# A change to a kernel

A Trainium2 kernel in raw Bass. Each change is traced through the code before it is run; then its result is given, and at the end why.

## The inputs

The reference program's inputs, by name, type and shape:

~~~text
L0_attn_hidden_states: float32 [2, 2048, 256]
L0_attn_wq: float32 [256, 1024]
L0_attn_wk: float32 [256, 1024]
L0_attn_wv: float32 [256, 1024]
L0_attn_wo: float32 [1024, 256]
L0_attn_rel_bias: float32 [32, 16]
L0_ffn_gate_w: float32 [8, 256]
L0_ffn_gate_b: float32 [8]
L0_ffn_expert_w: float32 [8, 256, 256]
L0_ffn_expert_b: float32 [8, 256]
~~~

## The kernel

This version passes the check below. Parts that the changes do not touch are left out, as marked.

~~~python
import numpy as np
import concourse.bass as bass
from concourse import mybir
from contextlib import ExitStack
B, S, D = 2, 2048, 256
H, DK = 16, 64
PAIRS = H // 2
BUCKETS = 32
E = 8
KT = D // 128
TT = S // 128
QC = 512
CHUNKS = S // QC
QT = QC // 128
BAND = 3 * 128
EPS = 1e-5
M_UNIT = 256.0
STEPS = B * CHUNKS * TT
BUCKET_FROM = [0, 1, 2, 3, 4, 5, 6, 7, 8, 12, 16, 23, 32, 46, 64, 91]
MAX_ROW = 96
W_UNIT = 64.0
def key_tiles(c):
    near = [j for j in range(QT * c - 1, QT * c + QT + 1) if 0 <= j < TT]
    return [j for j in range(TT) if j not in near] + near
def band_span(c, j):
    lo, hi = max(128 * (j - 1), QC * c), min(128 * (j + 2), QC * (c + 1))
    return (lo - QC * c, hi - QC * c, lo - 128 * (j - 1)) if lo < hi else None
def pre_span(i, kc):
    lo, hi = max(128 * (i - 1), 512 * kc), min(128 * (i + 2), 512 * (kc + 1))
    return (lo - 512 * kc, hi - 512 * kc, lo - 128 * (i - 1)) if lo < hi else None
PIECES = QT * 2 * 4
PER_STEP = 3
LAST_PRE = (PIECES - 1) // PER_STEP
POOL_SUMS = LAST_PRE + 1
PSUM_P = POOL_SUMS - 1
PSUM_V = TT - POOL_SUMS - 1
RING = 4
SLOTS = B * CHUNKS
FILLS = 3 * 4
G_ALL = SLOTS * PAIRS
FF = E * KT
LN_STEPS = 2 * TT + 7
JOBS = {1: ("proj", 0), 3: ("den", 0), 5: ("proj", 1), 7: ("proj", 2), 10: ("y", 0), 11: ("y", 1), 12: ("max", 0), 14: ("proj", 3)}
DIVIDE_AT = 5
def jobs_of(g):
    out = []
    for s, (kind, n) in sorted(JOBS.items()):
        if kind == "proj":
            if g % CHUNKS == CHUNKS - 1:
                continue
            n += 4 * (g % CHUNKS)
        out.append((s, kind, n))
    return out
def pieces_of(s):
    return range(PER_STEP * s, min(PER_STEP * (s + 1), PIECES)) if s <= LAST_PRE else range(0)
# ... lines 56 to 69 left out
def layer(nc, x, w_pairs, wo, rel_bias, gate_wT, gate_b, expert_wT, expert_bT, onehot, rows, eye, out, w_scratch, t_scratch):
    f32, f16 = mybir.dt.float32, mybir.dt.float16
    ACT, ALU, AX = mybir.ActivationFunctionType, mybir.AluOpType, mybir.AxisListType
    ctx = ExitStack()
    with ctx:
        def sb(name, shape, dt):
            return ctx.enter_context(nc.sbuf_tensor(name, shape, dt))
        def pb(name, shape, dt):
            return ctx.enter_context(nc.psum_tensor(name, shape, dt))
        def sem(name):
            return ctx.enter_context(nc.semaphore(name))
# ... lines 81 to 85 left out
        prob = sb("prob", [128, RING, 2, QC], f32)
        accv = sb("accv", [128, 2, QC], f32)
        accp = sb("accp", [128, 2, QC], f32)
        o_raw = sb("o_raw", [128, QC], f32)
        rden = sb("rden", [128, QC], f32)
        o_n = sb("o_n", [128, QC], f32)
        t1 = sb("t1", [128, 2, BAND], f32)
        t2f = sb("t2f", [128, 2, BAND], f32)
        t2 = sb("t2", [128, 2, BAND], f16)
        w3 = sb("w3", [128, 3, KT, 128], f32)
        wh = sb("wh", [128, 3, KT, 128], f16)
        wl = sb("wl", [128, 3, KT, 128], f16)
        wo_s = sb("wo_s", [128, PAIRS + 1, D], f32)
        ident = sb("ident", [128, 128], f32)
        ident16 = sb("ident16", [128, 128], f16)
        ones = sb("ones", [128, 128], f32)
        mpart = sb("mpart", [128, 2, QT, 4], f32)
        mcol = sb("mcol", [128, 2 * QT], f32)
        mrow = sb("mrow", [2 * QT, 128], f16)
        rowc = sb("rowc", [96, 3, TT], f32)
# ... lines 106 to 121 left out
        def area(n, lo=0, hi=128):
            return qk[lo:hi, 2 * S * n:2 * S * (n + 1)]
        def by_query(n):
            return [area(n + b).rearrange("p (c h q) -> p c h q", c=CHUNKS, h=2) for b in range(B)]
        def by_key(n):
            return [area(n + b).rearrange("p (h s) -> p h s", h=2) for b in range(B)]
# ... lines 128 to 142 left out
        pre = pb("pre", [128, 2, 512], f32)
        po = pb("po", [128, 512], f32)
        pm = pb("pm", [128, 512], f32)
        consts_in = sem("consts_in")
        rel_in = sem("rel_in")
        set_pool = sem("set_pool")
# ... lines 149 to 163 left out
        t2_cast = sem("t2_cast")
        fill = sem("fill")
        hi_a = sem("hi_a")
        lo_v = sem("lo_v")
        v_a = sem("v_a")
        far_set = sem("far_set")
        q_dup = sem("q_dup")
        k_dup = sem("k_dup")
        pre_ready = sem("pre_ready")
        pre_used = sem("pre_used")
        m_col = sem("m_col")
# ... lines 175 to 177 left out
        st_ready = sem("st_ready")
# ... lines 179 to 181 left out
        o_out = sem("o_out")
        sum_v = sem("sum_v")
        sum_p = sem("sum_p")
        joined = sem("joined")
        den_ready = sem("den_ready")
        den_out = sem("den_out")
        divided = sem("divided")
        y_ready = sem("y_ready")
        y_add = sem("y_add")
        y_zero = sem("y_zero")
# ... lines 192 to 211 left out
        NBAND = sum(band_span(c, j) is not None for c in range(CHUNKS) for j in range(TT)) * B
        GROUPS = TT // 4
        def step_of(n):
            g, s = divmod(n % STEPS, TT)
            return g, s, key_tiles(g % CHUNKS)[s]
        def band_of(n):
            g, s, j = step_of(n)
            return band_span(g % CHUNKS, j)
        def sums_before(i, n, pool):
            g, s = divmod(n, TT)
            if pool:
                return (i * SLOTS + g + 1) * PSUM_P + max(s, 1)
            return (i * SLOTS + g + 1) * PSUM_V + max(s - POOL_SUMS, 1)
        @block.sync
        def _(sp):
# ... lines 227 to 233 left out
            sp.dma_start(far[64:96, 0, :], rel_bias[31:32, :].broadcast_to((32, H))).then_inc(rel_in, 16)
            sp.dma_start(far[64:96, 1, :], rel_bias[15:16, :].broadcast_to((32, H))).then_inc(rel_in, 16)
            sp.dma_start(w3[:, :, :, :].rearrange("p n k c -> p (n k c)"), w_pairs[0, :, :]).then_inc(w_in, 16)
            sp.dma_start(wo_s[:, 1:PAIRS + 1, :], wo.rearrange("(a p) n -> p a n", p=128)).then_inc(consts_in, 16)
            sp.dma_start(gwT[:, :, :], gate_wT.rearrange("(k p) e -> p k e", p=128)).then_inc(consts_in, 16)
            sp.dma_start(eb[:, :], expert_bT).then_inc(consts_in, 16)
            sp.dma_start(g1[0:1, 0, :], gate_b).then_inc(consts_in, 16)
            sp.wait_ge(dist_out, 2)
            sp.dma_start(w_scratch, by_dist).then_inc(scratch_out, 16)
# ... lines 243 to 250 left out
            def duplicates(count, b):
                sp.wait_ge(hi_a, count * 16 + 8)
                sp.dma_start(q2[b][0:64, :, :, :], q1[b][0:64, :, :, :]).then_inc(q_dup, 16)
                sp.wait_ge(hi_a, count * 16 + 16)
                sp.dma_start(k2[b][64:128, :, :], k1[b][0:64, :, :]).then_inc(k_dup, 16)
            def max_in(G, g):
                sp.wait_ge(m_row, G + 1)
                sp.dma_start(q1[g // CHUNKS][MAX_ROW:MAX_ROW + 1, g % CHUNKS, :, :].rearrange("p h (t q) -> p (h t) q", q=128),
                             mrow[:, :]).then_inc(m_in, 16)
            duplicates(0, 0)
            max_in(0, 0)
            with sp.Fori(0, PAIRS) as i:
# ... lines 263 to 266 left out
                sp.dma_start(w3[:, :, :, :].rearrange("p n k c -> p (n k c)"),
                             w_pairs[bass.ds(i + 1, 1), :, :].rearrange("a p n -> p (a n)")).then_inc(w_in, 16)
                sp.wait_ge(t2_cast, i + 1)
                sp.dma_start(t2f[:, :, :], t_scratch[1, bass.ds(2 * i + 2, 2), :, :].rearrange("h p u -> p h u")).then_inc(t2_in, 16)
                for g in range(SLOTS):
                    if g % CHUNKS == 2:
                        duplicates(i * B + g // CHUNKS + 1, 1 - g // CHUNKS)
                    max_in(i * SLOTS + g + 1, (g + 1) % SLOTS)
            sp.wait_ge(y_ready, 2 * (G_ALL + 1))
            sp.wait_ge(exp_done, STEPS * PAIRS + 3)
            sp.wait_ge(pv_done, STEPS * PAIRS + RING)
            sp.wait_ge(sum_v, (G_ALL + 1) * PSUM_V)
            sp.wait_ge(sum_p, (G_ALL + 1) * PSUM_P)
            sp.wait_ge(q_dup, 16 * (B * PAIRS + 1))
# ... lines 281 to 289 left out
        @block.gpsimd
        def _(pool):
            nc.gpsimd.memset(ones[:, :], 1.0).then_inc(set_pool, 1)
            nc.gpsimd.memset(wo_s[:, 0, :], 0.0).then_inc(set_pool, 1)
            nc.gpsimd.memset(accp[:, :, :], 1.0).then_inc(sum_p, PSUM_P)
            pool.nop().then_inc(divided, 1)
            def divide(G):
                pool.wait_ge(den_out, G + 1)
                pool.wait_ge(o_out, G + 1)
                pool.wait_ge(y_ready, 2 * G + 2)
                nc.gpsimd.tensor_tensor(o_n[:, :], o_raw[:, :], rden[:, :], ALU.mult).then_inc(divided, 1)
            with pool.Fori(0, PAIRS) as i:
                for n in range(STEPS):
                    g, s, _ = step_of(n)
                    G = i * SLOTS + g
                    if 1 <= s < POOL_SUMS:
                        pool.wait_ge(exp_done, i * STEPS + n + 3)
                        if s == 1:
                            pool.wait_ge(joined, G + 1)
                            a, d = prob[:, 0, :, :], prob[:, 1, :, :]
                        else:
                            pool.wait_ge(sum_p, (G + 1) * PSUM_P + s - 1)
                            a, d = accp[:, :, :], prob[:, s % RING, :, :]
                        nc.gpsimd.tensor_tensor(accp[:, :, :], a, d, ALU.add).then_inc(sum_p, 1)
                    if s == DIVIDE_AT:
                        divide(G)
            divide(G_ALL)
        @block.tensor
        def _(pe):
            def transposes(k):
                for g in range(GROUPS):
                    n = k * GROUPS + g
                    pe.wait_ge(xn_ready, n + 1)
                    if n >= 2:
                        pe.wait_ge(xh_a, KT * (n - 1))
                        pe.wait_ge(xl_v, KT * (n - 1))
                    for a in range(KT):
                        for t in range(4):
                            last = nc.tensor.transpose(st[:, 2 * (g % 2) + a, 128 * t:128 * t + 128],
                                                       xn[:, g % 2, D * t + 128 * a:D * t + 128 * a + 128], ident[:, :])
                    last.then_inc(tr_ready, 1)
            def project(b, f, bank):
# ... lines 332 to 336 left out
                else:
                    for t in range(4):
                        at = S * b + 128 * (4 * (f - 8) + t)
                        terms = [(t_[:, k, at:at + 128], w[:, 2, k, :]) for k in range(KT) for w, t_ in ((wh, xh), (wl, xh), (wh, xl))]
                        for n, (t_, w) in enumerate(terms):
                            last = nc.tensor.matmul(bank[:, 128 * t:128 * t + 128], t_, w, start=(n == 0), stop=(n == len(terms) - 1))
                last.then_inc(fill, 1)
            def scores(i, n):
                g, s, j = step_of(n)
                b, c = divmod(g, CHUNKS)
                G = i * SLOTS + n // TT
                if s == 0:
                    pe.wait_ge(m_in, (G + 1) * 16)
                    if c == 0:
                        P = i * B + n // (CHUNKS * TT)
                        pe.wait_ge(q_dup, P * 16 + 16)
                        pe.wait_ge(k_dup, P * 16 + 16)
                        pe.wait_ge(lo_v, P * 16 + 16)
                pe.wait_ge(exp_done, i * STEPS + n + 1)
                for h in range(2):
                    o = st[:, 2 * (n % 2) + h, :]
                    nc.tensor.matmul(o, k1[b][0:MAX_ROW + 1, h, 128 * j:128 * j + 128], q1[b][0:MAX_ROW + 1, c, h, :],
                                     start=True, stop=False)
                    last = nc.tensor.matmul(o, k2[b][:, h, 128 * j:128 * j + 128], q2[b][:, c, h, :], start=False, stop=True)
                last.then_inc(st_ready, 1)
            def piece(G, g, u):
                b, c = divmod(g, CHUNKS)
                t, h, kc = u // 8, u // 4 % 2, u % 4
                pe.wait_ge(pre_used, G * PIECES + u + 1)
                o = pre[:, u % 2, :]
                span = pre_span(QT * c + t, kc)
                last = nc.tensor.matmul(o, q1[b][0:MAX_ROW, c, h, 128 * t:128 * t + 128],
                                        k1[b][0:MAX_ROW, h, 512 * kc:512 * kc + 512], start=True, stop=span is None)
                if span:
                    lo, hi, at = span
                    last = nc.tensor.matmul(o[:, lo:hi], ident16[:, :], t2[:, h, at:at + hi - lo], start=False, stop=True)
                last.then_inc(pre_ready, 1)
            def maxima(G):
                pe.wait_ge(m_col, G + 1)
                nc.tensor.transpose(pm[0:2 * QT, 0:128], mcol[:, :], ident[:, :]).then_inc(m_tr, 1)
            def values(i, n):
                g, s, j = step_of(n)
                pe.wait_ge(exp_done, i * STEPS + n + 3)
                if s == 0:
                    pe.wait_ge(o_out, i * SLOTS + g + 1)
                    if g % CHUNKS == 0:
                        pe.wait_ge(v_a, (i * B + g // CHUNKS) * 4 + 4)
                for h in range(2):
                    last = nc.tensor.matmul(po[64 * h:64 * h + 64, :], v[:, g // CHUNKS, j, 64 * h:64 * h + 64],
                                            prob[:, n % RING, h, :], start=(s == 0), stop=(s == TT - 1))
                last.then_inc(pv_done, 1)
            def denominators(G):
                pe.wait_ge(joined, G + 1)
                for h in range(2):
                    last = nc.tensor.matmul(pm[64 * h:64 * h + 64, :], ones[:, 0:64], accv[:, h, :], start=True, stop=True)
                last.then_inc(den_ready, 1)
            def output(G, n, hp1):
                pe.wait_ge(divided, G + 2)
                for t in range(2):
                    last = nc.tensor.matmul(pm[:, D * t:D * t + D], o_n[:, 128 * (2 * n + t):128 * (2 * n + t) + 128],
                                            wo_s[:, bass.ds(hp1, 1), :].rearrange("p a d -> p (a d)"), start=True, stop=True)
                last.then_inc(y_ready, 1)
            def bank_left(i, g, job):
                s, kind, n = job
                G = i * SLOTS + g
                if kind == "den":
                    pe.wait_ge(den_out, G + 1)
                elif kind == "y":
                    pe.wait_ge(y_add, 2 * G + n + 3)
                elif kind == "max":
                    pe.wait_ge(m_row, G + 2)
                elif n < 8:
                    pe.wait_ge(lo_v, (i * B + g // CHUNKS + 1) * 16 + 2 * n + 2)
                else:
                    pe.wait_ge(v_a, (i * B + g // CHUNKS + 1) * 4 + n - 7)
            pe.nop().then_inc(pv_done, RING)
            pe.nop().then_inc(y_ready, 2)
            pe.wait_ge(consts_in, 16 * 7)
            pe.wait_ge(set_v, 1)
            for n in range(2):
                nc.tensor.matmul(pre[0:H, n, :], rb[:, 2, :], hot[:, n, :], start=True, stop=True).then_inc(dist_ready, 1)
            for b in range(B):
                transposes(b)
# ... lines 420 to 432 left out
                piece(0, 0, u)
            maxima(0)
            pe.wait_ge(v_a, 4)
            scores(0, 0)
            pe.wait_ge(set_pool, 2)
            with pe.Fori(0, PAIRS) as i:
                before = (SLOTS - 1, jobs_of(SLOTS - 1)[-1])
                for n in range(STEPS):
                    g, s, _ = step_of(n)
                    G = i * SLOTS + g
                    scores(i, n + 1)
                    if s <= LAST_PRE:
                        if s == 0 and g % CHUNKS == CHUNKS - 1:
                            pe.wait_ge(far_set, (i * B + g // CHUNKS + 1) * 2 + 2)
                            pe.wait_ge(hi_a, (i * B + g // CHUNKS + 1) * 16 + 16)
                            if g == SLOTS - 1:
                                pe.wait_ge(t2_cast, i + 2)
                        for u in pieces_of(s):
                            piece(G + 1, (g + 1) % SLOTS, u)
                    values(i, n)
                    for at, kind, k in jobs_of(g):
                        if at != s:
                            continue
                        if before[0] > g:
# ... lines 457 to 465 left out
                        elif kind == "den":
                            denominators(G)
                        elif kind == "y":
                            output(G, k, i if g == 0 else i + 1)
                        else:
                            maxima(G + 1)
            pe.wait_ge(m_row, G_ALL + 1)
            denominators(G_ALL)
            pe.wait_ge(den_out, G_ALL + 1)
            for n in range(2):
                if n:
                    pe.wait_ge(y_add, 2 * G_ALL + 3)
                output(G_ALL, n, PAIRS)
            pe.wait_ge(y_add, 2 * G_ALL + 4)
            def back(b, t):
                n = b * CHUNKS + t
                pe.wait_ge(ff_acc, (n + 1) * FF)
                if n:
                    pe.wait_ge(ft_out, n)
                for a in range(4):
                    for k in range(KT):
                        last = nc.tensor.transpose(pre[:, a // 2, D * (a % 2) + 128 * k:D * (a % 2) + 128 * k + 128],
                                                   accf[t % 2][:, k, 128 * a:128 * a + 128], ident[:, :])
                last.then_inc(ft_ready, 1)
# ... lines 490 to 518 left out
        def _(act):
            def ln_sqrt(k):
                act.wait_ge(ln_add, k + 1)
                nc.scalar.activation(std[:, :], var[:, :], ACT.Sqrt).then_inc(ln_sq, 1)
            def high_tokens(k):
                for g in range(GROUPS):
                    act.wait_ge(tr_ready, k * GROUPS + g + 1)
                    for a in range(KT):
                        at = S * (k % B) + 512 * g
                        act.activation(xh[:, a, at:at + 512], st[:, 2 * (g % 2) + a, :], ACT.Copy,
                                       accum_out=psums[:, a, g:g + 1]).then_inc(xh_a, 1)
            def split_weights(k):
                act.wait_ge(w_in, 16 * (k + 1))
                nc.scalar.activation(wh[:, :, :, :], w3[:, :, :, :], ACT.Copy, scale=W_UNIT).then_inc(w_hi, 1)
            def high(b, f, bank, P):
                act.wait_ge(fill, P * FILLS + f + 1)
                if f < 8:
                    t = f % 4
                    for h in range(2):
                        dst = q1[b][0:64, t, h, :] if f < 4 else k1[b][0:64, h, QC * t:QC * t + QC]
                        nc.scalar.activation(dst, bank[64 * h:64 * h + 64, :], ACT.Copy, scale=1.0 / W_UNIT).then_inc(hi_a, 1)
                else:
                    nc.scalar.activation(v[:, b, 4 * (f - 8):4 * (f - 8) + 4, :].rearrange("p t d -> p (t d)"), bank,
                                         ACT.Copy, scale=1.0 / W_UNIT).then_inc(v_a, 1)
            def cast_table(k):
                act.wait_ge(t2_in, 16 * (k + 1))
                nc.scalar.activation(t2[:, :, :], t2f[:, :, :], ACT.Copy).then_inc(t2_cast, 1)
            def max_row(G):
                act.wait_ge(m_tr, G + 1)
                nc.scalar.activation(mrow[:, :], pm[0:2 * QT, 0:128], ACT.Copy, scale=-1.0 / M_UNIT).then_inc(m_row, 1)
            def probs(i, n, bands):
                g, s, _ = step_of(n)
                if band_of(n):
                    bands += 1
                    act.wait_ge(band_in, i * NBAND + bands + 1)
                else:
                    act.wait_ge(st_ready, i * STEPS + n + 1)
                act.wait_ge(pv_done, i * STEPS + n + 1)
                was = n - RING
                pool = was % TT < POOL_SUMS
                act.wait_ge(sum_p if pool else sum_v, sums_before(i, was, pool))
                nc.scalar.activation(prob[:, n % RING, :, :], st[:, 2 * (n % 2):2 * (n % 2) + 2, :], ACT.Exp).then_inc(exp_done, 1)
                return bands
            def out_of_psum(i, g):
                act.wait_ge(pv_done, i * STEPS + (g + 1) * TT + RING)
                act.wait_ge(divided, i * SLOTS + g + 2)
                nc.scalar.activation(o_raw[:, :], po[:, :], ACT.Copy).then_inc(o_out, 1)
            act.wait_ge(dist_ready, 2)
            for n in range(2):
                nc.scalar.activation(by_dist[:, n, :], pre[0:H, n, :], ACT.Copy).then_inc(dist_out, 1)
# ... lines 569 to 573 left out
                high(0, f, st[:, f % 4, :], 0)
                if f == 7:
                    cast_table(0)
            max_row(0)
            act.nop().then_inc(exp_done, 2)
            act.wait_ge(scratch_out, 16)
            probs(0, 0, 0)
            with act.Fori(0, PAIRS) as i:
                bands = 0
                for n in range(STEPS):
                    g, s, _ = step_of(n)
                    G = i * SLOTS + g
                    bands = probs(i, n + 1, bands)
                    if s == TT - 1:
                        out_of_psum(i, g)
                    if s == 0 and g == CHUNKS - 1:
                        split_weights(i + 1)
                    if s == 0 and g == SLOTS - 1:
                        cast_table(i + 1)
                    for at, kind, k in jobs_of(g):
                        if at == s:
# ... lines 595 to 617 left out
        def _(dve):
            def statistics(k, src, b):
                base = k * LN_STEPS
                for t in range(TT):
                    nc.vector.bn_stats(stats[:, t, :], src[:, TT * b + t, :]).then_inc(lnv, 1)
                dve.wait_ge(lnv, base + TT)
                for t in range(TT):
                    nc.vector.bn_aggr(mv[:, t, :], stats[:, t, :]).then_inc(lnv, 1)
                dve.wait_ge(lnv, base + 2 * TT)
                nc.vector.tensor_scalar(var[:, :], mv[:, :, 1], EPS, None, ALU.add).then_inc(ln_add, 1)
                dve.wait_ge(ln_sq, k + 1)
                nc.vector.reciprocal(rstd[:, :], std[:, :]).then_inc(lnv, 1)
                dve.wait_ge(lnv, base + 2 * TT + 1)
                nc.vector.tensor_tensor(newton[:, :], rstd[:, :], rstd[:, :], ALU.mult).then_inc(lnv, 1)
                dve.wait_ge(lnv, base + 2 * TT + 2)
                nc.vector.tensor_tensor(newton[:, :], newton[:, :], var[:, :], ALU.mult).then_inc(lnv, 1)
                dve.wait_ge(lnv, base + 2 * TT + 3)
                nc.vector.tensor_scalar(newton[:, :], newton[:, :], -0.5, 1.5, ALU.mult, ALU.add).then_inc(lnv, 1)
                dve.wait_ge(lnv, base + 2 * TT + 4)
                nc.vector.tensor_tensor(rstd[:, :], rstd[:, :], newton[:, :], ALU.mult).then_inc(lnv, 1)
                dve.wait_ge(lnv, base + 2 * TT + 5)
            def low_tokens(k, g):
                for a in range(KT):
                    n = (k * GROUPS + g) * KT + a
                    at = S * (k % B) + 512 * g
                    dve.wait_ge(xh_a, n + 1)
                    nc.vector.tensor_tensor(xl[:, a, at:at + 512], st[:, 2 * (g % 2) + a, :], xh[:, a, at:at + 512],
                                            ALU.subtract).then_inc(xl_v, 1)
# ... lines 646 to 661 left out
            def residual(ln, r, b):
                for t in range(TT):
                    a = TT * b + t
                    last = nc.vector.tensor_scalar(y[:, a, :], y[:, a, :], mv[:, t, 0:1], rstd[:, t:t + 1], ALU.subtract, ALU.mult)
                last.then_inc(lnv, 1)
                dve.wait_ge(lnv, ln * LN_STEPS + 2 * TT + 6)
                dve.wait_ge(xr_in[b], 16)
                for t in range(TT):
                    a = TT * b + t
                    nc.vector.tensor_tensor(xr[:, a, :], xr[:, a, :], y[:, a, :], ALU.add).then_inc(res, 1)
                dve.wait_ge(res, r * TT + TT)
                nc.vector.memset(g1[0:1, 6, 1:2], 0.0).then_inc(lnv, 1)
            def low_weights(k):
                dve.wait_ge(w_hi, k + 1)
                nc.vector.scalar_tensor_tensor(wl[:, :, :, :], w3[:, :, :, :], W_UNIT, wh[:, :, :, :],
                                               ALU.mult, ALU.subtract).then_inc(w_lo, 1)
            def far_rows(first, b):
                for h in range(2):
                    nc.vector.tensor_scalar(q1[b][64:96, :, h, :].rearrange("p c (t q) -> p c t q", q=128),
                                            rowc[64:96, 1, :].rearrange("p (c t) -> p c t", c=CHUNKS).unsqueeze(3).broadcast_to((32, CHUNKS, QT, 128)),
                                            farv[64:96, bass.ds(first + h, 1)], None, ALU.mult).then_inc(far_set, 1)
            def low(b, f, bank, P):
                t = f % 4
                for h in range(2):
                    dve.wait_ge(hi_a, P * 16 + 2 * f + h + 1)
                    hi = q1[b][0:64, t, h, :] if f < 4 else k1[b][0:64, h, QC * t:QC * t + QC]
                    lo = q2[b][64:128, t, h, :] if f < 4 else k2[b][0:64, h, QC * t:QC * t + QC]
                    nc.vector.scalar_tensor_tensor(lo, bank[64 * h:64 * h + 64, :], 1.0 / W_UNIT, hi,
                                                   ALU.mult, ALU.subtract).then_inc(lo_v, 1)
            def piece_max(G, u):
                t, h, kc = u // 8, u // 4 % 2, u % 4
                dve.wait_ge(pre_ready, G * PIECES + u + 1)
                nc.vector.reduce_max(mpart[:, h, t, kc:kc + 1], pre[:, u % 2, :], AX.X).then_inc(pre_used, 1)
                if u == PIECES - 1:
                    dve.wait_ge(pre_used, G * PIECES + PIECES + 2)
                    nc.vector.reduce_max(mcol[:, :], mpart[:, :, :, :].rearrange("p h t k -> p (h t) k"), AX.X).then_inc(m_col, 1)
            def band(i, n, bands):
                span = band_of(n)
                if not span:
                    return bands
                lo, hi, at = span
                dve.wait_ge(st_ready, i * STEPS + n + 1)
                if bands == 0:
                    dve.wait_ge(t1_in, 16 * (i + 1))
                o = st[:, 2 * (n % 2):2 * (n % 2) + 2, lo:hi]
                nc.vector.tensor_tensor(o, o, t1[:, :, at:at + hi - lo], ALU.add).then_inc(band_in, 1)
                return bands + 1
            def add_probs(i, n):
                g, s, _ = step_of(n)
                k = s - POOL_SUMS
                G = i * SLOTS + g
                if k < 1:
                    return
                dve.wait_ge(exp_done, i * STEPS + n + 3)
                if k == 1:
                    dve.wait_ge(den_ready, G + 1)
                    a = prob[:, (n - 1) % RING, :, :]
                else:
                    dve.wait_ge(sum_v, (G + 1) * PSUM_V + k - 1)
                    a = accv[:, :, :]
                nc.vector.tensor_tensor(accv[:, :, :], a, prob[:, n % RING, :, :], ALU.add).then_inc(sum_v, 1)
            def join(G):
                dve.wait_ge(sum_v, (G + 1) * PSUM_V)
                dve.wait_ge(sum_p, (G + 1) * PSUM_P)
                nc.vector.tensor_tensor(accv[:, :, :], accv[:, :, :], accp[:, :, :], ALU.add).then_inc(joined, 1)
            def invert(G):
                dve.wait_ge(den_ready, G + 1)
                dve.wait_ge(divided, G + 1)
                nc.vector.reciprocal(rden[:, :], pm[:, :]).then_inc(den_out, 1)
            def add_output(G, g, n):
                dve.wait_ge(y_ready, 2 * G + n + 3)
                at = ((g - 1) % SLOTS) * QT + 2 * n
                o = y[:, at:at + 2, :].rearrange("p t d -> p (t d)")
                nc.vector.tensor_tensor(o, o, pm[:, :], ALU.add).then_inc(y_add, 1)
            dve.wait_ge(rel_in, 64)
            dve.wait_ge(consts_in, 16 * 7)
            nc.vector.tensor_tensor(rb[:, 2, :], rb[:, 0, :], rb[:, 1, :], ALU.subtract).then_inc(set_v, 1)
            nc.vector.tensor_tensor(far[64:96, 2, :], far[64:96, 0, :], far[64:96, 1, :], ALU.subtract).then_inc(set_v, 1)
            dve.wait_ge(set_v, 2)
# ... lines 741 to 767 left out
            nc.vector.memset(y[:, :, :], 0.0).then_inc(y_zero, 1)
            dve.wait_ge(y_zero, 1)
            nc.vector.memset(accv[:, :, :], 1.0).then_inc(sum_v, PSUM_V)
            nc.vector.memset(o_raw[:, :], 0.0).then_inc(o_out, 1)
            dve.nop().then_inc(y_add, 2)
            dve.nop().then_inc(pre_used, 2)
            dve.nop().then_inc(band_in, 1)
            for u in range(PIECES):
                piece_max(0, u)
            with dve.Fori(0, PAIRS) as i:
                bands = 0
                for n in range(STEPS):
                    g, s, _ = step_of(n)
                    G = i * SLOTS + g
                    bands = band(i, n + 1, bands)
                    for u in pieces_of(s):
                        piece_max(G + 1, u)
                    if s:
                        add_probs(i, n - 1)
                    elif g:
                        add_probs(i, n - 1)
# ... lines 789 to 805 left out
                                add_output(G, g, k)
            join(G_ALL)
            invert(G_ALL)
            for n in range(2):
                add_output(G_ALL, 0, n)
            dve.wait_ge(ew_hi, 1)
            nc.vector.scalar_tensor_tensor(ewl, ewf, W_UNIT, ewh, ALU.mult, ALU.subtract).then_inc(ew_lo, 1)
            dve.wait_ge(y_add, 2 * (G_ALL + 2))
            for b in range(B):
                statistics(B + 3 * b, y, b)
                residual(B + 3 * b, 2 * b, b)
# ... lines 817 to 841 left out
                def ft_copy(t):
                    dve.wait_ge(ft_ready, b * CHUNKS + t + 1)
                    nc.vector.tensor_copy(y[:, TT * b + 4 * t:TT * b + 4 * t + 4, :].rearrange("p a d -> p (a d)"),
                                          pre[:, :, :].rearrange("p a n -> p (a n)")).then_inc(ft_out, 1)
# ... lines 846 to 863 left out
def kernel(L0_attn_hidden_states, L0_attn_wq, L0_attn_wk, L0_attn_wv, L0_attn_wo, L0_attn_rel_bias,
# ... lines 865 to 880 left out
    aps = [nc.dram_tensor(n, a.shape, mybir.dt.from_np(a.dtype), kind="ExternalInput").ap() for n, a in arrays.items()]
    out = nc.dram_tensor("out", (B, S, D), mybir.dt.float32, kind="ExternalOutput").ap()
    tables = nc.dram_tensor("t_scratch", (2, H + 2, 128, BAND), mybir.dt.float32, kind="Internal").ap()
    scratch = nc.dram_tensor("w_scratch", (H, 2, 512), mybir.dt.float32, kind="Internal").ap()
# ... lines 885 to 888 left out
~~~

## The check

Each version is built for the chip and then run in the instruction-level simulator with its race detector on. The run must end, and the outputs must be finite and agree with the reference within bounds. A version can fail by a data race, a semaphore race, a deadlock, NaN or inf, wrong values, a read of memory that it has not written, or a refusal by the build. The simulator fills memory that was never written with NaN and refuses most reads of bytes that still belong to an earlier tile. The race detector takes semaphore waits and drains, with what follows from them, as order. Queue order serves between TensorE's matmuls and transposes, except in the row-tile case below; on another engine it does not order a compute instruction's write after an earlier compute instruction's read, whatever the distance. It also counts as data races, when nothing orders them, two engines on one PSUM bank and 32-partition quadrant, reads included; two matmuls from different row tiles of one tiling mode into one bank and quadrant; and two Pool instructions in which different Q7 cores both read or both write the same 16 partitions, the cores being counted from each operand's start partition. A wait on an engine's compute instruction covers its earlier compute instructions. Most reads of SBUF or PSUM bytes last written under another tensor's name are refused, padding included.

## Change 1, to the kernel above

~~~diff
--- before.py
+++ after.py
@@ -40,8 +40,12 @@
 G_ALL = SLOTS * PAIRS
 FF = E * KT
 LN_STEPS = 2 * TT + 7
-JOBS = {1: ("proj", 0), 3: ("den", 0), 5: ("proj", 1), 7: ("proj", 2), 10: ("y", 0), 11: ("y", 1), 12: ("max", 0), 14: ("proj", 3)}
-DIVIDE_AT = 5
+JOBS = {0: ("proj", 0), 2: ("den", 0), 4: ("y", 0), 5: ("y", 1), 6: ("y", 2), 7: ("y", 3), 9: ("proj", 1), 11: ("proj", 2),
+        12: ("max", 0), 14: ("proj", 3)}
+TREE = 5
+TREE_AT = [PIECES // 2 - 1, PIECES - 1]
+def piece_of(u):
+    return u // 8, u // 2 % 4, u % 2
 def jobs_of(g):
     out = []
     for s, (kind, n) in sorted(JOBS.items()):
@@ -86,20 +90,21 @@
         prob = sb("prob", [128, RING, 2, QC], f32)
         accv = sb("accv", [128, 2, QC], f32)
         accp = sb("accp", [128, 2, QC], f32)
-        o_raw = sb("o_raw", [128, QC], f32)
-        rden = sb("rden", [128, QC], f32)
-        o_n = sb("o_n", [128, QC], f32)
+        o_raw = sb("o_raw", [128, 2, QC], f32)
+        rden = sb("rden", [128, 2, QT], f32)
+        s16 = sb("s16", [128, 2, S], f16)
+        mhead = sb("mhead", [128, 2], f32)
         t1 = sb("t1", [128, 2, BAND], f32)
         t2f = sb("t2f", [128, 2, BAND], f32)
         t2 = sb("t2", [128, 2, BAND], f16)
         w3 = sb("w3", [128, 3, KT, 128], f32)
         wh = sb("wh", [128, 3, KT, 128], f16)
         wl = sb("wl", [128, 3, KT, 128], f16)
-        wo_s = sb("wo_s", [128, PAIRS + 1, D], f32)
+        wo_p = [sb(f"wo_p{n}", [128, D], f32) for n in range(2)]
         ident = sb("ident", [128, 128], f32)
         ident16 = sb("ident16", [128, 128], f16)
         ones = sb("ones", [128, 128], f32)
-        mpart = sb("mpart", [128, 2, QT, 4], f32)
+        mpart = sb("mpart", [128, QT, 4], f32)
         mcol = sb("mcol", [128, 2 * QT], f32)
         mrow = sb("mrow", [2 * QT, 128], f16)
         rowc = sb("rowc", [96, 3, TT], f32)
@@ -185,7 +190,9 @@
         joined = sem("joined")
         den_ready = sem("den_ready")
         den_out = sem("den_out")
-        divided = sem("divided")
+        wo_in = [sem("wo_in0"), sem("wo_in1")]
+        copied = sem("copied")
+        tree = sem("tree")
         y_ready = sem("y_ready")
         y_add = sem("y_add")
         y_zero = sem("y_zero")
@@ -234,7 +241,6 @@
             sp.dma_start(far[64:96, 0, :], rel_bias[31:32, :].broadcast_to((32, H))).then_inc(rel_in, 16)
             sp.dma_start(far[64:96, 1, :], rel_bias[15:16, :].broadcast_to((32, H))).then_inc(rel_in, 16)
             sp.dma_start(w3[:, :, :, :].rearrange("p n k c -> p (n k c)"), w_pairs[0, :, :]).then_inc(w_in, 16)
-            sp.dma_start(wo_s[:, 1:PAIRS + 1, :], wo.rearrange("(a p) n -> p a n", p=128)).then_inc(consts_in, 16)
             sp.dma_start(gwT[:, :, :], gate_wT.rearrange("(k p) e -> p k e", p=128)).then_inc(consts_in, 16)
             sp.dma_start(eb[:, :], expert_bT).then_inc(consts_in, 16)
             sp.dma_start(g1[0:1, 0, :], gate_b).then_inc(consts_in, 16)
@@ -269,10 +275,13 @@
                 sp.wait_ge(t2_cast, i + 1)
                 sp.dma_start(t2f[:, :, :], t_scratch[1, bass.ds(2 * i + 2, 2), :, :].rearrange("h p u -> p h u")).then_inc(t2_in, 16)
                 for g in range(SLOTS):
+                    if g < 2:
+                        sp.wait_ge(y_ready, (i * SLOTS + g) * QT + 1)
+                        sp.dma_start(wo_p[g][:, :], wo[bass.ds(i * 128, 128), :]).then_inc(wo_in[g], 16)
                     if g % CHUNKS == 2:
                         duplicates(i * B + g // CHUNKS + 1, 1 - g // CHUNKS)
                     max_in(i * SLOTS + g + 1, (g + 1) % SLOTS)
-            sp.wait_ge(y_ready, 2 * (G_ALL + 1))
+            sp.wait_ge(y_ready, QT * G_ALL + 1)
             sp.wait_ge(exp_done, STEPS * PAIRS + 3)
             sp.wait_ge(pv_done, STEPS * PAIRS + RING)
             sp.wait_ge(sum_v, (G_ALL + 1) * PSUM_V)
@@ -290,14 +299,8 @@
         @block.gpsimd
         def _(pool):
             nc.gpsimd.memset(ones[:, :], 1.0).then_inc(set_pool, 1)
-            nc.gpsimd.memset(wo_s[:, 0, :], 0.0).then_inc(set_pool, 1)
+            nc.gpsimd.memset(wo_p[1][:, :], 0.0).then_inc(set_pool, 1)
             nc.gpsimd.memset(accp[:, :, :], 1.0).then_inc(sum_p, PSUM_P)
-            pool.nop().then_inc(divided, 1)
-            def divide(G):
-                pool.wait_ge(den_out, G + 1)
-                pool.wait_ge(o_out, G + 1)
-                pool.wait_ge(y_ready, 2 * G + 2)
-                nc.gpsimd.tensor_tensor(o_n[:, :], o_raw[:, :], rden[:, :], ALU.mult).then_inc(divided, 1)
             with pool.Fori(0, PAIRS) as i:
                 for n in range(STEPS):
                     g, s, _ = step_of(n)
@@ -311,9 +314,6 @@
                             pool.wait_ge(sum_p, (G + 1) * PSUM_P + s - 1)
                             a, d = accp[:, :, :], prob[:, s % RING, :, :]
                         nc.gpsimd.tensor_tensor(accp[:, :, :], a, d, ALU.add).then_inc(sum_p, 1)
-                    if s == DIVIDE_AT:
-                        divide(G)
-            divide(G_ALL)
         @block.tensor
         def _(pe):
             def transposes(k):
@@ -341,7 +341,7 @@
                         for n, (t_, w) in enumerate(terms):
                             last = nc.tensor.matmul(bank[:, 128 * t:128 * t + 128], t_, w, start=(n == 0), stop=(n == len(terms) - 1))
                 last.then_inc(fill, 1)
-            def scores(i, n):
+            def scores_wait(i, n):
                 g, s, j = step_of(n)
                 b, c = divmod(g, CHUNKS)
                 G = i * SLOTS + n // TT
@@ -353,16 +353,20 @@
                         pe.wait_ge(k_dup, P * 16 + 16)
                         pe.wait_ge(lo_v, P * 16 + 16)
                 pe.wait_ge(exp_done, i * STEPS + n + 1)
-                for h in range(2):
+            def scores_head(n, h):
+                g, s, j = step_of(n)
+                b, c = divmod(g, CHUNKS)
+                if True:
                     o = st[:, 2 * (n % 2) + h, :]
                     nc.tensor.matmul(o, k1[b][0:MAX_ROW + 1, h, 128 * j:128 * j + 128], q1[b][0:MAX_ROW + 1, c, h, :],
                                      start=True, stop=False)
                     last = nc.tensor.matmul(o, k2[b][:, h, 128 * j:128 * j + 128], q2[b][:, c, h, :], start=False, stop=True)
-                last.then_inc(st_ready, 1)
+                if h == 1:
+                    last.then_inc(st_ready, 1)
             def piece(G, g, u):
                 b, c = divmod(g, CHUNKS)
-                t, h, kc = u // 8, u // 4 % 2, u % 4
-                pe.wait_ge(pre_used, G * PIECES + u + 1)
+                t, kc, h = piece_of(u)
+                pe.wait_ge(copied if h else pre_used, G * PIECES // 2 + u // 2 + 1)
                 o = pre[:, u % 2, :]
                 span = pre_span(QT * c + t, kc)
                 last = nc.tensor.matmul(o, q1[b][0:MAX_ROW, c, h, 128 * t:128 * t + 128],
@@ -372,13 +376,13 @@
                     last = nc.tensor.matmul(o[:, lo:hi], ident16[:, :], t2[:, h, at:at + hi - lo], start=False, stop=True)
                 last.then_inc(pre_ready, 1)
             def maxima(G):
-                pe.wait_ge(m_col, G + 1)
+                pe.wait_ge(m_col, 3 * G + 3)
                 nc.tensor.transpose(pm[0:2 * QT, 0:128], mcol[:, :], ident[:, :]).then_inc(m_tr, 1)
             def values(i, n):
                 g, s, j = step_of(n)
                 pe.wait_ge(exp_done, i * STEPS + n + 3)
                 if s == 0:
-                    pe.wait_ge(o_out, i * SLOTS + g + 1)
+                    pe.wait_ge(o_out, 2 * (i * SLOTS + g) + 2)
                     if g % CHUNKS == 0:
                         pe.wait_ge(v_a, (i * B + g // CHUNKS) * 4 + 4)
                 for h in range(2):
@@ -388,13 +392,20 @@
             def denominators(G):
                 pe.wait_ge(joined, G + 1)
                 for h in range(2):
-                    last = nc.tensor.matmul(pm[64 * h:64 * h + 64, :], ones[:, 0:64], accv[:, h, :], start=True, stop=True)
+                    for t in range(QT):
+                        last = nc.tensor.matmul(pm[:, QT * h + t:QT * h + t + 1], accv[:, h, 128 * t:128 * t + 128], ones[:, 0:1],
+                                                start=True, stop=True)
                 last.then_inc(den_ready, 1)
-            def output(G, n, hp1):
-                pe.wait_ge(divided, G + 2)
-                for t in range(2):
-                    last = nc.tensor.matmul(pm[:, D * t:D * t + D], o_n[:, 128 * (2 * n + t):128 * (2 * n + t) + 128],
-                                            wo_s[:, bass.ds(hp1, 1), :].rearrange("p a d -> p (a d)"), start=True, stop=True)
+            def output(G, t, w, loads):
+                if t == 0:
+                    pe.wait_ge(o_out, 2 * G + 2)
+                    if w == 1:
+                        pe.wait_ge(set_pool, 2)
+                    if loads is not None:
+                        pe.wait_ge(wo_in[w], 16 * loads)
+                for h in range(2):
+                    last = nc.tensor.matmul(pm[:, D * h:D * h + D], o_raw[:, h, 128 * t:128 * t + 128], wo_p[w][:, :],
+                                            start=True, stop=True)
                 last.then_inc(y_ready, 1)
             def bank_left(i, g, job):
                 s, kind, n = job
@@ -402,7 +413,7 @@
                 if kind == "den":
                     pe.wait_ge(den_out, G + 1)
                 elif kind == "y":
-                    pe.wait_ge(y_add, 2 * G + n + 3)
+                    pe.wait_ge(y_add, (G * QT + n + 1) * 2 + 2)
                 elif kind == "max":
                     pe.wait_ge(m_row, G + 2)
                 elif n < 8:
@@ -410,8 +421,8 @@
                 else:
                     pe.wait_ge(v_a, (i * B + g // CHUNKS + 1) * 4 + n - 7)
             pe.nop().then_inc(pv_done, RING)
-            pe.nop().then_inc(y_ready, 2)
-            pe.wait_ge(consts_in, 16 * 7)
+            pe.nop().then_inc(y_ready, 1)
+            pe.wait_ge(consts_in, 16 * 6)
             pe.wait_ge(set_v, 1)
             for n in range(2):
                 nc.tensor.matmul(pre[0:H, n, :], rb[:, 2, :], hot[:, n, :], start=True, stop=True).then_inc(dist_ready, 1)
@@ -433,23 +444,29 @@
                 piece(0, 0, u)
             maxima(0)
             pe.wait_ge(v_a, 4)
-            scores(0, 0)
+            scores_wait(0, 0)
+            for h in range(2):
+                scores_head(0, h)
             pe.wait_ge(set_pool, 2)
             with pe.Fori(0, PAIRS) as i:
                 before = (SLOTS - 1, jobs_of(SLOTS - 1)[-1])
                 for n in range(STEPS):
                     g, s, _ = step_of(n)
                     G = i * SLOTS + g
-                    scores(i, n + 1)
-                    if s <= LAST_PRE:
-                        if s == 0 and g % CHUNKS == CHUNKS - 1:
-                            pe.wait_ge(far_set, (i * B + g // CHUNKS + 1) * 2 + 2)
-                            pe.wait_ge(hi_a, (i * B + g // CHUNKS + 1) * 16 + 16)
-                            if g == SLOTS - 1:
-                                pe.wait_ge(t2_cast, i + 2)
-                        for u in pieces_of(s):
-                            piece(G + 1, (g + 1) % SLOTS, u)
+                    scores_wait(i, n + 1)
+                    us = list(pieces_of(s))
+                    if s == 0 and g % CHUNKS == CHUNKS - 1:
+                        pe.wait_ge(far_set, (i * B + g // CHUNKS + 1) * 2 + 2)
+                        pe.wait_ge(hi_a, (i * B + g // CHUNKS + 1) * 16 + 16)
+                        if g == SLOTS - 1:
+                            pe.wait_ge(t2_cast, i + 2)
+                    for h in range(2):
+                        scores_head(n + 1, h)
+                        if us:
+                            piece(G + 1, (g + 1) % SLOTS, us.pop(0))
                     values(i, n)
+                    for u in us:
+                        piece(G + 1, (g + 1) % SLOTS, u)
                     for at, kind, k in jobs_of(g):
                         if at != s:
                             continue
@@ -466,17 +483,18 @@
                         elif kind == "den":
                             denominators(G)
                         elif kind == "y":
-                            output(G, k, i if g == 0 else i + 1)
+                            output(G, k, 0 if g else 1, (i + 1) if g else None)
                         else:
                             maxima(G + 1)
             pe.wait_ge(m_row, G_ALL + 1)
             denominators(G_ALL)
             pe.wait_ge(den_out, G_ALL + 1)
-            for n in range(2):
-                if n:
-                    pe.wait_ge(y_add, 2 * G_ALL + 3)
-                output(G_ALL, n, PAIRS)
-            pe.wait_ge(y_add, 2 * G_ALL + 4)
+            pe.wait_ge(wo_in[1], 16 * PAIRS)
+            for t in range(QT):
+                if t:
+                    pe.wait_ge(y_add, (G_ALL * QT + t) * 2 + 2)
+                output(G_ALL, t, 1, None)
+            pe.wait_ge(y_add, (G_ALL + 1) * QT * 2 + 2)
             def back(b, t):
                 n = b * CHUNKS + t
                 pe.wait_ge(ff_acc, (n + 1) * FF)
@@ -543,6 +561,13 @@
             def cast_table(k):
                 act.wait_ge(t2_in, 16 * (k + 1))
                 nc.scalar.activation(t2[:, :, :], t2f[:, :, :], ACT.Copy).then_inc(t2_cast, 1)
+            def copy_piece(G, u):
+                t, kc, _ = piece_of(u)
+                act.wait_ge(pre_ready, G * PIECES + u + 1)
+                if t % 2 == 0 and kc == 0:
+                    act.wait_ge(tree, (2 * G + t // 2 + 1) * TREE)
+                nc.scalar.activation(s16[:, t % 2, 512 * kc:512 * kc + 512], pre[:, 1, :], ACT.Copy,
+                                     scale=1.0 / M_UNIT).then_inc(copied, 1)
             def max_row(G):
                 act.wait_ge(m_tr, G + 1)
                 nc.scalar.activation(mrow[:, :], pm[0:2 * QT, 0:128], ACT.Copy, scale=-1.0 / M_UNIT).then_inc(m_row, 1)
@@ -561,8 +586,9 @@
                 return bands
             def out_of_psum(i, g):
                 act.wait_ge(pv_done, i * STEPS + (g + 1) * TT + RING)
-                act.wait_ge(divided, i * SLOTS + g + 2)
-                nc.scalar.activation(o_raw[:, :], po[:, :], ACT.Copy).then_inc(o_out, 1)
+                act.wait_ge(y_ready, (i * SLOTS + g + 1) * QT + 1)
+                for h in range(2):
+                    nc.scalar.activation(o_raw[64 * h:64 * h + 64, h, :], po[64 * h:64 * h + 64, :], ACT.Copy).then_inc(o_out, 1)
             act.wait_ge(dist_ready, 2)
             for n in range(2):
                 nc.scalar.activation(by_dist[:, n, :], pre[0:H, n, :], ACT.Copy).then_inc(dist_out, 1)
@@ -574,6 +600,9 @@
                 high(0, f, st[:, f % 4, :], 0)
                 if f == 7:
                     cast_table(0)
+            act.nop().then_inc(copied, 1)
+            for u in range(1, PIECES, 2):
+                copy_piece(0, u)
             max_row(0)
             act.nop().then_inc(exp_done, 2)
             act.wait_ge(scratch_out, 16)
@@ -584,6 +613,9 @@
                     g, s, _ = step_of(n)
                     G = i * SLOTS + g
                     bands = probs(i, n + 1, bands)
+                    for u in pieces_of(s):
+                        if u % 2:
+                            copy_piece(G + 1, u)
                     if s == TT - 1:
                         out_of_psum(i, g)
                     if s == 0 and g == CHUNKS - 1:
@@ -689,12 +721,25 @@
                     nc.vector.scalar_tensor_tensor(lo, bank[64 * h:64 * h + 64, :], 1.0 / W_UNIT, hi,
                                                    ALU.mult, ALU.subtract).then_inc(lo_v, 1)
             def piece_max(G, u):
-                t, h, kc = u // 8, u // 4 % 2, u % 4
-                dve.wait_ge(pre_ready, G * PIECES + u + 1)
-                nc.vector.reduce_max(mpart[:, h, t, kc:kc + 1], pre[:, u % 2, :], AX.X).then_inc(pre_used, 1)
+                t, kc, h = piece_of(u)
+                if h == 0:
+                    dve.wait_ge(pre_ready, G * PIECES + u + 1)
+                    nc.vector.reduce_max(mpart[:, t, kc:kc + 1], pre[:, 0, :], AX.X).then_inc(pre_used, 1)
                 if u == PIECES - 1:
-                    dve.wait_ge(pre_used, G * PIECES + PIECES + 2)
-                    nc.vector.reduce_max(mcol[:, :], mpart[:, :, :, :].rearrange("p h t k -> p (h t) k"), AX.X).then_inc(m_col, 1)
+                    dve.wait_ge(pre_used, (G + 1) * (PIECES // 2) + 1)
+                    nc.vector.reduce_max(mcol[:, 0:QT], mpart[:, :, :], AX.X).then_inc(m_col, 1)
+            def tree_max(G, k):
+                base = (2 * G + k + 1) * TREE
+                dve.wait_ge(copied, G * PIECES // 2 + 8 * (k + 1) + 1)
+                width, n = S // 2, 0
+                while width >= 128:
+                    nc.vector.tensor_tensor(s16[:, :, 0:width], s16[:, :, 0:width], s16[:, :, width:2 * width], ALU.max).then_inc(tree, 1)
+                    n += 1
+                    dve.wait_ge(tree, base + n)
+                    width //= 2
+                nc.vector.reduce_max(mhead[:, :], s16[:, :, 0:2 * width], AX.X).then_inc(tree, 1)
+                dve.wait_ge(tree, base + n + 1)
+                nc.vector.tensor_scalar(mcol[:, QT + 2 * k:QT + 2 * k + 2], mhead[:, :], M_UNIT, None, ALU.mult).then_inc(m_col, 1)
             def band(i, n, bands):
                 span = band_of(n)
                 if not span:
@@ -726,15 +771,17 @@
                 nc.vector.tensor_tensor(accv[:, :, :], accv[:, :, :], accp[:, :, :], ALU.add).then_inc(joined, 1)
             def invert(G):
                 dve.wait_ge(den_ready, G + 1)
-                dve.wait_ge(divided, G + 1)
-                nc.vector.reciprocal(rden[:, :], pm[:, :]).then_inc(den_out, 1)
-            def add_output(G, g, n):
-                dve.wait_ge(y_ready, 2 * G + n + 3)
-                at = ((g - 1) % SLOTS) * QT + 2 * n
-                o = y[:, at:at + 2, :].rearrange("p t d -> p (t d)")
-                nc.vector.tensor_tensor(o, o, pm[:, :], ALU.add).then_inc(y_add, 1)
+                nc.vector.reciprocal(rden[:, :, :].rearrange("p h t -> p (h t)"), pm[:, 0:2 * QT]).then_inc(den_out, 1)
+                dve.wait_ge(den_out, G + 1)
+            def add_output(G, g, t):
+                at = ((g - 1) % SLOTS) * QT + t
+                dve.wait_ge(y_ready, G * QT + t + 2)
+                for h in range(2):
+                    nc.vector.scalar_tensor_tensor(y[:, at, :], pm[:, D * h:D * h + D], rden[:, h, t:t + 1], y[:, at, :],
+                                                   ALU.mult, ALU.add).then_inc(y_add, 1)
+                    dve.wait_ge(y_add, (G * QT + t) * 2 + h + 3)
             dve.wait_ge(rel_in, 64)
-            dve.wait_ge(consts_in, 16 * 7)
+            dve.wait_ge(consts_in, 16 * 6)
             nc.vector.tensor_tensor(rb[:, 2, :], rb[:, 0, :], rb[:, 1, :], ALU.subtract).then_inc(set_v, 1)
             nc.vector.tensor_tensor(far[64:96, 2, :], far[64:96, 0, :], far[64:96, 1, :], ALU.subtract).then_inc(set_v, 1)
             dve.wait_ge(set_v, 2)
@@ -768,12 +815,15 @@
             nc.vector.memset(y[:, :, :], 0.0).then_inc(y_zero, 1)
             dve.wait_ge(y_zero, 1)
             nc.vector.memset(accv[:, :, :], 1.0).then_inc(sum_v, PSUM_V)
-            nc.vector.memset(o_raw[:, :], 0.0).then_inc(o_out, 1)
+            nc.vector.memset(o_raw[:, :, :], 0.0).then_inc(o_out, 2)
             dve.nop().then_inc(y_add, 2)
-            dve.nop().then_inc(pre_used, 2)
+            dve.nop().then_inc(pre_used, 1)
+            dve.nop().then_inc(tree, TREE)
             dve.nop().then_inc(band_in, 1)
             for u in range(PIECES):
                 piece_max(0, u)
+                if u in TREE_AT:
+                    tree_max(0, TREE_AT.index(u))
             with dve.Fori(0, PAIRS) as i:
                 bands = 0
                 for n in range(STEPS):
@@ -782,6 +832,8 @@
                     bands = band(i, n + 1, bands)
                     for u in pieces_of(s):
                         piece_max(G + 1, u)
+                        if u in TREE_AT:
+                            tree_max(G + 1, TREE_AT.index(u))
                     if s:
                         add_probs(i, n - 1)
                     elif g:
@@ -806,11 +858,11 @@
                                 add_output(G, g, k)
             join(G_ALL)
             invert(G_ALL)
-            for n in range(2):
-                add_output(G_ALL, 0, n)
+            for t in range(QT):
+                add_output(G_ALL, 0, t)
             dve.wait_ge(ew_hi, 1)
             nc.vector.scalar_tensor_tensor(ewl, ewf, W_UNIT, ewh, ALU.mult, ALU.subtract).then_inc(ew_lo, 1)
-            dve.wait_ge(y_add, 2 * (G_ALL + 2))
+            dve.wait_ge(y_add, (G_ALL + 1) * QT * 2 + 2)
             for b in range(B):
                 statistics(B + 3 * b, y, b)
                 residual(B + 3 * b, 2 * b, b)
~~~

### Trace

**Step 1. The diff in order.**
- Constants: `JOBS` gets den at 2, y at 4 to 7, proj at 0, 9, 11, 14. `TREE = 5`, `TREE_AT = [15, 31]`, and `piece_of` interleaves heads. `DIVIDE_AT` goes.
- Buffers: `o_raw` and `rden` reshaped; `s16`, `mhead`, `wo_p` new; `rden` small; `o_n` and `wo_s` gone; `mpart` smaller. Semaphores `wo_in`, `copied`, `tree` come, `divided` goes.
- sync: `wo_s` load removed, two `wo_p` loads per `i`.
- gpsimd: divide removed.
- tensor: `scores` is split into a wait and two heads; pieces sit between heads; `denominators`, `output` and their counts change.
- scalar: `copy_piece`; `out_of_psum` writes two half blocks.
- vector: `piece_max` for head 0, `tree_max` for head 1, new `invert` and `add_output`.

**Step 2. Piece hand-off.** Is a `pre` bank rewritten too early? `piece` waits for `copied if h else pre_used` at `G * PIECES // 2 + u // 2 + 1`. Each starts at 1 by a nop and gains 16 per G. For G=0, u=2 the wait is `pre_used` 2, which is the nop plus the reduction of u=0. For u=17 it is `copied` 9, the nop plus the copies of 1..15. For G=1, u=0 it is 17. Each is exactly the release of u-2 in that bank, so those waits close it.

**Step 3. Tree.** Widths 1024, 512, 256, 128 give four `tensor_tensor`, then a reduction of 0:128: five increments, equal to `TREE`. ACT waits for `(2 * G + t // 2 + 1) * TREE` before the first copy of a pair: 5 for G=0 k=0, 10 for k=1, 15 for G=1 k=0. `tree_max` waits for `copied` at 9, then 17. Is `mhead` overwritten while the k=0 `tensor_scalar` reads it? The k=1 reduction follows `dve.wait_ge(tree, base + n)` on later DVE instructions, which covers the earlier one. `m_col` gains three per G, and `maxima` waits for `3 * G + 3`. Columns 0:4 are head 0, and 4:6, 6:8 head 1, the old order. The f16 value is only the subtracted maximum, already rounded to f16 in `mrow`.

**Step 4. Denominators and output.** Each [128,1] matmul is its own start/stop group in `pm`. The Trainium skill's PSUM page says that a start clears bits, not data, so the other seven columns survive. `rden[:, h, t]` is per query, matching output rows. `o_raw` is zeroed, and ACT fills only 64h:64h+64 in plane h, so each half of `pm` holds one head. `y_add` starts at 2, and G=0,t=0 reaches 3 and 4. `bank_left` for n=0 waits for 4, matching. `rden` is rewritten after the `y_add` self-waits. `consts_in` loses one load and its waits drop to `16 * 6`.

**Step 5. Removed `divided` waits.** They guarded `o_raw`, `rden` and `o_n`, which is gone. `out_of_psum` now waits for `y_ready` at `(G+1)*4+1`, after the four outputs that read the old `o_raw`; `invert` relies on DVE self-waits. The PE wait for `o_out` at `2G+2` orders the memset before the matmuls. These are replaced soundly.

**Step 6. `wo_p`.** The load to `wo_p[0]` at iteration i waits for `y_ready` 32i+1, after G=8i-1. The load to `wo_p[1]` waits for 32i+5, after G=8i. Who waits for their landing? For g≥1, `wo_in[0]` at 16(i+1). For g=0 the call is `output(G, k, 0 if g else 1, (i + 1) if g else None)`, so `loads` is None and only `set_pool` is awaited. At i=1, g=0 the matmuls read `wo_p[1]`, whose DMA was issued in i=0, with no printed wait on `wo_in[1]` until after the loop. The Trainium skill's DMA page says that only the full count of the completion semaphore shows landed data, and that a later k = 1 DMA's count says nothing about an earlier k = 16 DMA's other 15 engines. If nothing else that PE waits for covers that load, that is an unordered read at n=0..127 of i=1, steps 4 to 7.

**Step 7. PE step order.** Does moving waits ahead of the score heads close a cycle? The old body ran `scores(i, n + 1)` whole and then the waits for `far_set`, `hi_a`, `t2_cast`. The new body runs `scores_wait(i, n + 1)`, then under `if s == 0 and g % CHUNKS == CHUNKS - 1:` those waits, then `scores_head(n + 1, h)`, whose h=1 increments `st_ready`.

Ordinary trip, i=0, n=1 (s=1): piece 3 between the heads and piece 4 after the second wait for u=1 and u=2, released by ACT and DVE in their step 0. Piece 5 comes after `values` and waits for u=3, released after `probs(0,2)`, whose scores are already issued. No cycle there. At s=5, the ACT copy of 17 needs the tree over 1..15, which needs only copies issued before it.

g=3, s=0: `hi_a` ≥ 32. The first 16 come from the start, the rest from q and k projections in g=0 and 1, so ACT has passed them. `far_set` ≥ 4 rests on calls in a left-out part of the DVE loop; not guessed at.

g=7, s=0, i=0: n=112. PE stands at `pe.wait_ge(t2_cast, i + 2)`, that is 2, before the heads of 113. `t2_cast` is 1 after `cast_table(0)`. The second increment is `cast_table(i + 1)` on ACT, in step n=112, and there it follows `bands = probs(i, n + 1, bands)`.

**Step 8. Does `probs(0, 113)` need the blocked scores?** g=7, c=3, `key_tiles(3)` puts tiles 0..10 first, then 11..15. At s=1, j=1; `band_span(3, 1)` has lo = max(0, 1536), hi = min(384, 2048), so None. ACT waits for `st_ready` ≥ 114. `scores` for 0 adds one before the loop, and steps 0..111 add 112 for n=1..112: 113. The 114th is the increment of `scores_head(113, 1)`, behind PE's `t2_cast` wait. PE waits for ACT's cast, and ACT waits for PE's scores. In-order queues leave no way round. SP's `t2f` load waits only for `t2_cast` ≥ 1 and cannot help. The old order issued scores 113 first.

**Step 9. Anything earlier?** The start order of PE pieces and ACT `high` is partly left out, but `maxima(0)` is followed only by the `v_a` wait, so projections come before the pieces. Nothing printed before n=112 of i=0 races: `s16`, `mcol`, `pre`, `o_raw` and `pm` all have waits. Operands are legal: one PSUM input each, f16 tree in SBUF, partitions 0 or 64. Big buffers shrink with `wo_s` and `o_n` going and `rden` made small.

**Step 10. Ranking.** The cycle at i=0, n=112 is certain on every schedule and comes before the `wo_p[1]` read at i=1, which is never reached. The forecast is a hang: PE at `t2_cast` 2, ACT at `st_ready` 114, the other engines waiting behind them.

Verdict before the run: it deadlocks (chance of passing: 3 in 100).

### Result

The version deadlocked.

~~~text
DeadlockException: Deadlock detected!
simulate(): machine quiescent with 10 timeline(s) still parked — deadlock:
  Core 0: ACT waits for PE, PE waits for ACT.
  The program has branches, so an instruction said to be still to come may never run.
  Core 0: ACT is stuck at I-7205 (EventSemaphore, just before kernel.py:585): st_ready (Sem134) is 113 and must be >= 114. PE I-1165 (Matmult, kernel.py:363) adds 1 on each pass of its loop, and PE is stuck in that loop at I-3922; 127 more instructions would add to it.
  Core 0: PE is stuck at I-3922 (Matmult, kernel.py:361): t2_cast (Sem120) is 1 and must be >= 2. ACT I-7224 (Activation, kernel.py:563) would add 1, but comes 6 instructions after I-7205, where ACT is stuck.
  Core 0: SP is stuck at I-191 (DMACopy, kernel.py:264): m_row (Sem132) is 8 and must be >= 9. ACT I-5708 (Activation, kernel.py:573) adds 1 on each pass of its loop, and ACT is stuck in that loop at I-7205; 7 more instructions would add to it.
  Core 0: PL is stuck at I-731 (RegisterAlu, just before kernel.py:316): exp_done (Sem136) is 115 and must be >= 116. ACT I-5499 (Activation, kernel.py:585) adds 1 on each pass of its loop, and ACT is stuck in that loop at I-7205; 127 more instructions would add to it.
  Core 0: DVE is stuck at I-10005 (TensorReduce, kernel.py:727): pr
~~~

## Trying a fix

Steps 7 and 8: `t2_cast` 1 against 2 holds PE, `st_ready` 113 against 114 holds ACT. The printed `copy_piece` before `cast_table` would close the same cycle through `pre_ready`. Both orders are mended, together with step 6's missing `wo_in[1]` wait. The DVE line is cut.

~~~diff
--- before.py
+++ after.py
@@ -456,5 +456,8 @@
                     scores_wait(i, n + 1)
                     us = list(pieces_of(s))
-                    if s == 0 and g % CHUNKS == CHUNKS - 1:
+                    turn = s == 0 and g % CHUNKS == CHUNKS - 1
+                    if turn:
+                        for h in range(2):
+                            scores_head(n + 1, h)
                         pe.wait_ge(far_set, (i * B + g // CHUNKS + 1) * 2 + 2)
                         pe.wait_ge(hi_a, (i * B + g // CHUNKS + 1) * 16 + 16)
@@ -462,5 +465,6 @@
                             pe.wait_ge(t2_cast, i + 2)
                     for h in range(2):
-                        scores_head(n + 1, h)
+                        if not turn:
+                            scores_head(n + 1, h)
                         if us:
                             piece(G + 1, (g + 1) % SLOTS, us.pop(0))
@@ -484,5 +488,5 @@
                             denominators(G)
                         elif kind == "y":
-                            output(G, k, 0 if g else 1, (i + 1) if g else None)
+                            output(G, k, 0 if g else 1, (i + 1) if g else i)
                         else:
                             maxima(G + 1)
@@ -614,7 +618,4 @@
                     G = i * SLOTS + g
                     bands = probs(i, n + 1, bands)
-                    for u in pieces_of(s):
-                        if u % 2:
-                            copy_piece(G + 1, u)
                     if s == TT - 1:
                         out_of_psum(i, g)
@@ -623,4 +624,7 @@
                     if s == 0 and g == SLOTS - 1:
                         cast_table(i + 1)
+                    for u in pieces_of(s):
+                        if u % 2:
+                            copy_piece(G + 1, u)
                     for at, kind, k in jobs_of(g):
                         if at == s:
~~~

At n=112 PE issues both heads, so `st_ready` reaches 114, ACT casts, PE issues pieces 0 and 1, and ACT copies piece 1. At g=0 the wait on `wo_in[1]` is 16 * i: 0 in the first pass, then the preceding load. The next load follows those outputs through `y_ready`. No buffer or increment is added. The risk is a fault beyond n=112 or in left-out lines, which the hang hid; the printed counts agree, so passing is likely. Chance of passing: 77 in 100.

The patched version passed the check.

The run confirms that the patched version ends with right values and no race in the simulator; it was not run on a chip. The patch cures the cycle and keeps the change, but gives up the interleaving of piece 0 between the heads at s=0 of g=3 and g=7. At g=3 the failing run got past change 1's order, so the cycle at n=112 did not need the new order there. Neither the `copy_piece` move nor the `wo_in[1]` wait was tested alone, so neither is proven necessary by a run.

## Why change 1 failed

The rule is that an engine stops at its unmet wait, so a cycle exists when each of two engines holds the other's awaited increment behind its own wait. It comes from the code and the first message. Before change 1, `scores(i, n + 1)` was issued whole ahead of the `t2_cast` wait, and ACT had no `copy_piece` to pass before the cast. The wait values are schedule-independent, so a chip would hang too (not run).

The trace in hindsight. The forecast was right about the hang, and steps 7 and 8 decided it. Step 6 says "an unordered read at n=0..127 of i=1, steps 4 to 7"; the g=0 outputs are only at n=4..7. Step 8 did not look at ACT's `copy_piece(G + 1, 1)`, which stood between `probs` and the cast and needed a piece behind the same PE wait. The patched version adds the `wo_in[1]` wait. Whether the check would have reported its absence is not shown by these runs. The Trainium skill's DMA page gives the chip rule: a later k = 1 DMA's completion says nothing about an earlier k = 16 DMA's other 15 engines (not run). `far_set` in step 7 rested on left-out lines; the message does not name it as a blocker.

To carry over. When a wait moves ahead of an instruction that raises a semaphore, check whether the engine supplying the awaited value first needs that semaphore, or anything else behind the wait, counting both at the rare trips where the wait applies.
